# A change to a kernel

A Trainium2 kernel in raw Bass. Each change is traced through the code before it is run; then its result is given, and at the end why.

## The inputs

From the reference program:

~~~python
kernel_name = 'mk_recurrent_d1_jaxref_r8_2f2a8e'
~~~

The reference program's inputs, by name, type and shape:

~~~text
L0_attn_hidden_states: float32 [4, 256, 512]
L0_attn_W_in: float32 [2048, 512]
L0_attn_conv_w: float32 [1024, 4]
L0_attn_conv_b: float32 [1024]
L0_attn_Wx: float32 [64, 1024]
L0_attn_dt_ln_w: float32 [32]
L0_attn_b_ln_w: float32 [16]
L0_attn_c_ln_w: float32 [16]
L0_attn_Wdt: float32 [1024, 32]
L0_attn_dt_bias: float32 [1024]
L0_attn_A: float32 [1024, 16]
L0_attn_D_param: float32 [1024]
L0_attn_W_out: float32 [512, 1024]
L0_ffn_gate_w: float32 [8, 512]
L0_ffn_gate_b: float32 [8]
L0_ffn_expert_w: float32 [8, 512, 512]
L0_ffn_expert_b: float32 [8, 512]
~~~

## The kernel

This version passes the check below. Parts that the changes do not touch are left out, as marked.

~~~python
import concourse.bass as bass
from concourse import mybir
from contextlib import ExitStack
F32 = mybir.dt.float32
U32 = mybir.dt.uint32
ALU = mybir.AluOpType
ACT = mybir.ActivationFunctionType
AX = mybir.AxisListType
P = 128
BATCHES, STEPS, HID = 4, 256, 512
CHAN, STATES, TAPS, RANK = 1024, 16, 4, 32
SSM = RANK + 2 * STATES
EXPERTS = 8
TOKENS = BATCHES * STEPS
TT = TOKENS // P
TB = STEPS // P
KT = HID // P
JT = CHAN // P
UNITS = BATCHES * JT
NC = 4
CH = STATES // NC
CW = NC * STEPS
CHUNKS = UNITS * CH
GJ = 4
GW = TB * CHAN // GJ
ETILES = TT + EXPERTS - 1
SLOTS = ETILES * P
LN_EPS, RMS_EPS = 1e-5, 1e-6
PAIRS = UNITS // 2
BP = JT // 2
R_STATE, R_U, R_DELTA, R_YD = 6, 12, 4, 16
POOLED = 1
PRODUCT_AHEAD = 3
C_ID, C_TRI, C_ONE = 0, P, 2 * P
C_GRP = 3 * P
C_IOTA = C_GRP + SSM
C_IOTA8 = C_IOTA + EXPERTS
C_STEP = C_IOTA8 + EXPERTS
C_TILE = C_STEP + EXPERTS
C_MASK = C_TILE + ETILES
C_ALL = C_MASK + EXPERTS * TT
V_TAP, V_CB, V_DTB, V_D, V_A = 0, TAPS, TAPS + 1, TAPS + 2, TAPS + 3
V_ALL = V_A + STATES
SUM = 2
POOLED_UNITS = (1, 3, 4, 5, 6, 8, 10, 11, 12, 13, 14, 16, 17, 18, 19, 21, 22, 23, 24, 26, 27, 29, 30, 31)
B_LOAD_AT = ((26, 28, 29, 29), (29, 30, 27, 29), (30, 31, 27, 31))
AT = {
# ... lines 48 to 91 left out
FIRST = ("UA", "OA", "G", "LG", "XM", "FG", "BE", "E", "CH", "DP", "DE", "XS", "X", "XR", "B", "OF", "D", "OL",
         "XP", "OM", "XN", "UC", "XT", "BL", "OQ", "SU", "EV", "GA", "DX", "RO", "U", "RP", "DW", "T", "RT", "LN",
         "SC", "O", "OP", "BA", "TA", "DM", "Y", "XA", "OR")
LAST = CHUNKS + SUM + 3
# ... lines 96 to 121 left out
def timetable():
    at = {q: [] for q in range(-1, LAST + 1)}
    def put(q, *task):
        at[q].append(task)
    at[-1] = [("LN", 0), ("LN", 1), ("LF", 0), ("LF", 1), ("T", 0), ("T", 1), ("TA", 0), ("TA", 1),
              ("LN", 2), ("LN", 3), ("LF", 2), ("LF", 3),
              ("U", 0), ("UA", 0), ("UC", 0), ("U", 1), ("UA", 1), ("UC", 1), ("SU", 0),
              ("U", 2), ("UA", 2), ("UC", 2), ("SU", 1), ("U", 3), ("UA", 3), ("UC", 3), ("T", 2), ("T", 3), ("SU", 2),
              ("TA", 2), ("TA", 3), ("SU", 3),
              ("LN", 4), ("LN", 5), ("LF", 4), ("LF", 5), ("X", 0), ("XS", 0), ("XM", 0), ("XR", 0),
              ("T", 4), ("T", 5), ("LG", 0), ("LG", 1),
              ("XP", 0), ("TA", 4), ("TA", 5), ("XN", 0), ("LN", 6), ("LN", 7), ("LF", 6), ("CL", 0),
              ("D", 0), ("BB", 0), ("DX", 0), ("DP", 0), ("DW", 0), ("DM", 0)]
    at[0] = [("T", 6), ("TA", 6), ("LG", 2), ("LG", 3), ("LG", 4), ("LG", 5), ("LG", 6), ("T", 7), ("TA", 7), ("G", 0, 0)]
    at[1] = [("GA", 0, 0), ("LG", 7), ("G", 0, 1)]
    at[2] = [("GA", 0, 1)]
    for kind, steps in AT.items():
        for task, q in zip(tasks_of(kind), steps):
            put(q, *task)
    for q in range(1, LAST + 1):
        at[q].sort(key=lambda t: FIRST.index("SU" if t[0] in ("SG", "SF") else t[0]))
    return at
TIMES = timetable()
PLAN = [(q, TIMES[q]) for q in range(-1, LAST + 1)]
ORDER = [t for _, ts in PLAN for t in ts]
PE_KINDS = ("T", "U", "X", "XM", "D", "G", "RT", "XT", "E", "B", "O", "OP")
JOBS = [t for t in ORDER if t[0] in PE_KINDS]
SPARE_BANKS = {("U", 2): "yp", ("U", 3): "wp", ("T", 2): "dA0 low", ("T", 3): "dA0 high", ("T", 5): "dA1 low"}
WARM = (3, 1)
BANK, BEFORE_IN_BANK, _had = {}, {}, [None, None]
for _t in JOBS:
    if _t in SPARE_BANKS:
        continue
    _b = 1 - BANK[("OP", 0)] if ("OP", 0) in BANK else len(BANK) % 2
    BANK[_t], BEFORE_IN_BANK[_t], _had[_b] = _b, _had[_b], _t
def pooled(q):
    return q % CH == POOLED and q // CH in POOLED_UNITS
def b_loads(b, c):
    return 16 * (b if c == 0 else b + 1)
def on_vector(chunks):
    return chunks - on_gpsimd(chunks)
def on_gpsimd(chunks):
    return sum(map(pooled, range(chunks)))
def ordinal(task):
    return [t for t in ORDER if t[0] == task[0]].index(task)
def ssm_moe_program(nc, x, w_u, w_g, chan, w_x, w_dt, norm_w, gate_b, gate_w, exp_w, exp_b, w_out, consts, out):
    xs = nc.dram_tensor("tokens_by_expert", (SLOTS, HID), F32, kind="Internal").ap()
    ys = nc.dram_tensor("expert_rows", (SLOTS, HID), F32, kind="Internal").ap()
    bc = nc.dram_tensor("bc_by_state", (BATCHES, 2 * STATES * STEPS), F32, kind="Internal").ap()
    ctx = ExitStack()
    with ctx:
        def sb(name, shape, dt=F32):
            return ctx.enter_context(nc.sbuf_tensor(name, shape, dt))
        def pb(name, shape):
            return ctx.enter_context(nc.psum_tensor(name, shape, F32))
        def sem(name):
            return ctx.enter_context(nc.semaphore(name))
        cst = sb("cst", [P, C_ALL])
        ident = cst[:, C_ID:C_ID + P]
        ch = sb("ch", [P, JT, V_ALL])
        rw = sb("rw", [P, EXPERTS])
# ... lines 183 to 193 left out
        ur = sb("ur", [P, R_U, STEPS])
        dl = sb("dl", [P, R_DELTA, STEPS])
        spx = sb("spx", [P, 2 * STEPS])
        ud = sb("ud", [P, 2, STEPS])
        wsb = sb("wsb", [P, 2 * STEPS])
        st = sb("st", [P, R_STATE, CW])
        bb = sb("bb", [P, STATES * STEPS])
# ... lines 201 to 209 left out
        xr = sb("xr", [P, TB, HID])
# ... lines 211 to 216 left out
        NE = EXPERTS * TT
        at, scratch = 0, {}
# ... lines 219 to 222 left out
        eq, cnt, tot, inc, lg, oneh, big = (scratch[n] for n in ("eq", "cnt", "tot", "inc", "lg", "oneh", "big"))
        s8 = scratch["s8"].rearrange("p (a e) -> p a e", e=EXPERTS)
        slot = sb("slot", [P, TT], U32)
        ek = sb("ek", [P, ETILES], U32)
        dA = [pb(f"dA{s}", [P, CW]) for s in range(2)]
        wp = pb("wp", [P, 2 * STEPS])
# ... lines 229 to 245 left out
        exp_done, wb_done, pb_done, scan_done, cm_done, nsum_done = (sem(n) for n in (
            "exp_done", "wb_done", "pb_done", "scan_done", "cm_done", "nsum_done"))
        filled = {n: sem(f"filled_{n}") for n in PE_KINDS + ("LG", "BL", "OR", "OQ", "OL")}
        freed = {n: sem(f"freed_{n}") for n in PE_KINDS[:-1] + ("LG", "BL")}
# ... lines 250 to 252 left out
        silu_u, silu_g, silu_f, ud_done = sem("silu_u"), sem("silu_g"), sem("silu_f"), sem("ud_done")
        sq_done, ms_done = sem("sq_done"), sem("ms_done")
        rms_log, rms_done = sem("rms_log"), sem("rms_done")
        spx_done, spe_done, spl_done = sem("spx_done"), sem("spe_done"), sem("spl_done")
        dt_half, abs_half, relu_half, exp_half, log_half, delta_half, w_half = (sem(n) for n in (
            "dt_half", "abs_half", "relu_half", "exp_half", "log_half", "delta_half", "w_half"))
        b_spread, b_copied = sem("b_spread"), sem("b_copied")
        delta_done, w_done, wp_done = sem("delta_done"), sem("w_done"), sem("wp_done")
        y_taken = sem("y_taken")
        oneh_done, routed = sem("oneh_done"), sem("routed")
        out_done, tail_mul, tail_done, chain = sem("out_done"), sem("tail_mul"), sem("tail_done"), sem("chain")
        last_half = sem("last_half")
        block = ctx.enter_context(nc.Block())
        def state(q):
            return st[:, q % R_STATE, :].rearrange("p (n t) -> p n t", n=NC)
        def bank(task):
            if task in SPARE_BANKS:
                return {"wp": wp, "yp": yp, "dA0 low": dA[0][:, 0:2 * STEPS], "dA0 high": dA[0][:, 2 * STEPS:4 * STEPS],
                        "dA1 low": dA[1][:, 0:2 * STEPS]}[SPARE_BANKS[task]]
            return mp[BANK[task]]
        def pair(ring, p, size):
            at = 2 * p % size
            return ring[:, at:at + 2, :].rearrange("p u t -> p (u t)")
        last_pair = wp[:, 0:STEPS], dA[0][:, 0:STEPS]
        def rows_of(b, tt):
            return fg[:, tt, :] if b < 2 else gt[:, 0, b - 2, tt * HID:(tt + 1) * HID]
        @block.sync
        def _(sp):
            def x_tile(t):
                return x[t * P:(t + 1) * P, :]
# ... lines 283 to 292 left out
            def store_bc(b):
                sp.wait_ge(freed["XM"], b + 1)
                sp.dma_start(bc[b].rearrange("(s t) -> s t", t=STEPS), nt[RANK:SSM, :]).then_inc(s_bc, 16)
            def load_bc(b, c, which):
                sp.wait_ge(s_bc, 16 * (b + 1))
                last = CH * JT * b - CH + c
                if which == 0:
                    if b:
                        sp.wait_ge(wb_done, on_vector(last + 1))
                    if b and c == POOLED:
                        sp.wait_ge(pb_done, on_gpsimd(last + 1))
                    src = bc[b, c * CW:(c + 1) * CW]
                    sp.dma_start(bb[:, c * CW:(c + 1) * CW], src.partition_broadcast(P)).then_inc(l_b[c], 16)
                else:
                    if b:
                        sp.wait_ge(cm_done, last + 1)
                    src = bc[b, (CH + c) * CW:(CH + c + 1) * CW]
                    sp.dma_start(cb[:, c * CW:(c + 1) * CW], src.partition_broadcast(P)).then_inc(l_c[c], 16)
            def load_expert_tokens(k):
                if k == 0:
                    sp.wait_ge(s_scat, 16 * TT)
                if k >= 2:
                    sp.wait_ge(filled["XT"], k - 1)
                sp.dma_start(xg[:, k % 2, :], xs[k * P:(k + 1) * P, :]).then_inc(l_xg[k % 2], 16)
            def load_expert_weights(k):
                s = k % 2
                if k == 0:
                    sp.wait_ge(s_scat, 16 * TT)
                    sp.wait_ge(freed["T"], TT)
                if k >= 2:
                    sp.wait_ge(filled["E"], k - 1)
                    sp.wait_ge(freed["E"], k - 1)
                e = sp.value_load(ek[0:1, k:k + 1], min_val=0, max_val=EXPERTS - 1)
                sp.dma_start(ew[:, s, :, :], exp_w[bass.ds(e, 1), :, :, :].rearrange("o p k h -> (o p) k h")).then_inc(l_e[s], 16)
                sp.dma_start(ebr[:, s, :], exp_b[bass.ds(e, 1), :].broadcast_to([P, HID])).then_inc(l_e[s], 16)
            def store_expert_tile(k):
                sp.wait_ge(freed["E"], k + 1)
                sp.dma_start(ys[k * P:(k + 1) * P, :], yr[:, :]).then_inc(s_ys, 16)
            def load_residual(b, tt):
                if b:
                    sp.wait_ge(s_out[tt], 16 * b)
                else:
                    sp.wait_ge(s_zero, 16)
                sp.dma_start(xr[:, tt, :], x_tile(TB * b + tt)).then_inc(l_xr[tt], 16)
            store_bc(0)
            for c, which in ((1, 0), (2, 0), (0, 1), (3, 0), (1, 1), (2, 1), (3, 1)):
                load_bc(0, c, which)
            for q, tasks in PLAN[1:]:
                b, r = divmod(q, CH * JT)
                for c in range(CH):
                    if b + 1 < BATCHES and r == B_LOAD_AT[b][c]:
                        load_bc(b + 1, c, 0)
                if 1 <= b < BATCHES and r < CH:
                    load_bc(b, r, 1)
                for t in tasks:
# ... lines 348 to 366 left out
                    if t[0] == "OA":
                        _, ob, tt = t
                        sp.wait_ge(out_done, TB * ob + tt + 1)
                        row = (TB * ob + tt) * P
                        sp.dma_start(out[row:row + P, :], xr[:, tt, :]).then_inc(s_out[tt], 16)
                    if t[0] == "O" and t[1] and t[2:] == (0, 0):
                        load_residual(t[1], 0)
# ... lines 374 to 377 left out
            for tt, done in ((1, tail_done), (0, out_done)):
                sp.wait_ge(done, 1 if tt else TB * (BATCHES - 1) + 1)
                row = (TB * (BATCHES - 1) + tt) * P
                sp.dma_start(out[row:row + P, :], xr[:, tt, :]).then_inc(s_out[tt], 16)
            for tt in range(TB):
                sp.wait_ge(s_out[tt], 16 * BATCHES)
        @block.gpsimd
        def _(pool):
            pool.memset(half[:, :], -0.5).then_inc(const_half, 1)
            pool.wait_ge(const_half, 1)
            def product(q):
                i, c = divmod(q, CH)
                pool.wait_ge(l_b[c], b_loads(i // JT, c))
                pool.wait_ge(w_done, i // 2 + 1)
                if q >= R_STATE:
                    pool.wait_ge(nsum_done, q - R_STATE + 1)
                nc.gpsimd.tensor_tensor(state(q), wsb[:, (i % 2) * STEPS:(i % 2 + 1) * STEPS].unsqueeze(1).broadcast_to([P, NC, STEPS]),
                                        bb[:, c * CW:(c + 1) * CW].rearrange("p (n t) -> p n t", n=NC),
                                        ALU.mult).then_inc(pb_done, 1)
            for q, tasks in PLAN:
                if 0 <= q < CHUNKS - 1:
# ... lines 399 to 401 left out
                    nc.gpsimd.tensor_tensor(st[:, q % R_STATE, :], st[:, q % R_STATE, :], cb[:, c * CW:(c + 1) * CW],
                                            ALU.mult).then_inc(cm_done, 1)
                    if q == 0:
                        pool.wait_ge(zeroed, 1)
                        pool.dma_start(xs.rearrange("(k p) h -> p k h", p=P),
                                       xr[:, 0:1, :].broadcast_to([P, ETILES, HID])).then_inc(s_zero, 16)
                    if pooled(q + PRODUCT_AHEAD) and q + PRODUCT_AHEAD < CHUNKS:
                        product(q + PRODUCT_AHEAD)
                for t in tasks:
# ... lines 411 to 414 left out
                    if t[0] == "DP":
                        p = t[1]
                        if p == 0:
                            pool.wait_ge(log_half, 1)
                            pool.wait_ge(relu_half, 1)
                            nc.gpsimd.tensor_tensor(dl[:, 0, :], dl[:, 0, :], spx[:, 0:STEPS], ALU.add).then_inc(delta_half, 1)
                            pool.wait_ge(spl_done, 1)
                            pool.wait_ge(freed["D"], 1)
                            nc.gpsimd.tensor_tensor(dl[:, 1, :], dl[:, 1, :], spx[:, STEPS:2 * STEPS], ALU.add).then_inc(delta_done, 1)
                            continue
                        pool.wait_ge(spl_done, p + 1)
                        pool.wait_ge(freed["D"], p + 1)
                        d = pair(dl, p, R_DELTA)
                        nc.gpsimd.tensor_tensor(d, d, spx[:, :], ALU.add).then_inc(delta_done, 1)
                    if t[0] == "DW":
                        p = t[1]
                        if p == 0:
                            pool.wait_ge(delta_done, 1)
                            pool.wait_ge(silu_u, 1)
                            nc.gpsimd.tensor_tensor(wsb[:, STEPS:2 * STEPS], dl[:, 1, :], ur[:, 1, :], ALU.mult).then_inc(w_done, 1)
                            continue
                        pool.wait_ge(delta_done, p + 1)
                        pool.wait_ge(silu_u, p + 1)
                        if p:
                            pool.wait_ge(wp_done, p)
                            pool.wait_ge(pb_done, on_gpsimd(2 * CH * p))
                        nc.gpsimd.tensor_tensor(wsb[:, :], pair(dl, p, R_DELTA), pair(ur, p, R_U), ALU.mult).then_inc(w_done, 1)
                    if t[0] == "SC":
                        if t[1] == 0:
                            pool.wait_ge(routed, 1)
# ... lines 445 to 460 left out
                    if t[0] == "OA":
                        _, b, tt = t
                        pool.wait_ge(freed["O"], 2 * (TB * b + tt + 1))
                        pool.wait_ge(l_xr[tt], 16 * (b + 1))
                        nc.gpsimd.tensor_tensor(xr[:, tt, :], xr[:, tt, :], rows_of(b, tt), ALU.add).then_inc(out_done, 1)
                    if t[0] == "OF":
                        pool.wait_ge(tail_mul, 1)
                        pool.wait_ge(l_xr[0], 16 * BATCHES)
                        nc.gpsimd.tensor_tensor(xr[:, 0, :], xr[:, 0, :], rows_of(BATCHES - 1, 0), ALU.add).then_inc(out_done, 1)
        @block.scalar
        def _(act):
            act.dma_start(cst[:, :], consts).then_inc(l_cst, 16)
            act.dma_start(ch[:, :, :], chan).then_inc(l_ch, 16)
            act.dma_start(wx[:, :, :], w_x).then_inc(l_wx, 16)
            act.dma_start(lnw[:, :], norm_w).then_inc(l_lnw, 16)
            act.dma_start(wdt[:, :], w_dt).then_inc(l_wdt, 16)
            act.dma_start(gw[:, :, :], gate_w).then_inc(l_gw, 16)
            act.dma_start(rw[:, :], gate_b.broadcast_to([P, EXPERTS])).then_inc(l_rw, 16)
            nc.scalar.preload_act_table_set("silu_and_others")
            act.wait_ge(l_ch, 16)
            def exps(q):
                i, c = divmod(q, CH)
                j = i % JT
                if q < 2:
                    act.wait_ge(cleared, q + 1)
                if q == 0:
                    act.wait_ge(delta_half, 1)
                elif c == 0:
                    act.wait_ge(delta_done, i // 2 + 1)
                if q >= 2:
                    act.wait_ge(scan_done, q - 1)
                for n in range(NC):
                    at = V_A + NC * c + n
                    last = nc.scalar.activation(dA[q % 2][:, n * STEPS + 1:(n + 1) * STEPS], dl[:, i % R_DELTA, 1:STEPS],
                                                ACT.Exp, scale=ch[:, j, at:at + 1])
                last.then_inc(exp_done, 1)
            def skip(i):
                act.wait_ge(silu_u, i // 2 + 1)
                if i >= 2:
                    act.wait_ge(nsum_done, CH * (i - 2) + 1)
                j = i % JT
                nc.scalar.activation(ud[:, i % 2, :], ur[:, i % R_U, :], ACT.Copy,
                                     scale=ch[:, j, V_D:V_D + 1]).then_inc(ud_done, 1)
            def softplus_in(h, m, abs_done, relu_done):
                s = spx[:, h * STEPS:(h + 1) * STEPS]
                nc.scalar.activation(s, m, ACT.Abs, bias=ch[:, h, V_DTB:V_DTB + 1]).then_inc(abs_done, 1)
                nc.scalar.activation(dl[:, h, :], m, ACT.Relu, bias=ch[:, h, V_DTB:V_DTB + 1]).then_inc(relu_done, 1)
            def softplus_out(h, abs_done, exp_done, log_done):
                s = spx[:, h * STEPS:(h + 1) * STEPS]
                act.wait_ge(abs_done, 1)
                nc.scalar.activation(s, s, ACT.Exp, scale=-1.0).then_inc(exp_done, 1)
                act.wait_ge(exp_done, 1)
                nc.scalar.activation(s, s, ACT.Ln, bias=1.0).then_inc(log_done, 1)
            def softplus_first_half():
                act.wait_ge(dt_half, 1)
                softplus_in(0, bank(("D", 0))[:, 0:STEPS], abs_half, relu_half)
                softplus_out(0, abs_half, exp_half, log_half)
                act.wait_ge(filled["D"], 1)
                softplus_in(1, wp[:, 0:STEPS], spx_done, freed["D"])
            def softplus_second_half():
                softplus_out(1, spx_done, spe_done, spl_done)
            def table(name):
                nc.scalar.preload_act_table_set(name)
            silus = ("SU", "SG", "SF")
            for q, tasks in PLAN:
                if 0 <= q < CHUNKS:
                    if q == 0:
                        exps(0)
                        softplus_second_half()
                    if q + 1 < CHUNKS:
                        exps(q + 1)
                        if q == 0:
                            skip(0)
                        if (q + 1) % CH == 0:
                            skip((q + 1) // CH)
                for at, t in enumerate(tasks):
                    n = ordinal(t)
                    if t == ("DX", 0):
                        softplus_first_half()
# ... lines 540 to 549 left out
                                             ).then_inc(freed["T"], 1)
                    if t[0] == "UA":
                        p = t[1]
                        if p >= R_U // 2:
                            before = p - R_U // 2
                            act.wait_ge(w_done, before + 1)
                            if before == 0:
                                act.wait_ge(wp_done, 1)
                            act.wait_ge(ud_done, 2 * before + 2)
                            act.wait_ge(filled["X"], before // BP + 1)
                        for h in range(2):
                            j = (2 * p + h) % JT
                            last = nc.scalar.activation(ur[:, (2 * p + h) % R_U, :], m[:, h * STEPS:(h + 1) * STEPS],
                                                        ACT.Identity, scale=ch[:, j, TAPS - 1:TAPS],
                                                        bias=ch[:, j, V_CB:V_CB + 1])
                        last.then_inc(ua_done, 1)
                    if t[0] == "XS":
                        b = t[1]
                        if b >= 1:
                            act.wait_ge(freed["XM"], b)
                            act.wait_ge(filled["D"], BP * b)
                            act.wait_ge(s_bc, 16 * b)
                        nc.scalar.activation(sq[:, :], m[0:SSM, 0:STEPS], ACT.Square).then_inc(sq_done, 1)
                        nc.scalar.activation(nt[:, :], m[0:SSM, 0:STEPS], ACT.Copy).then_inc(freed["X"], 1)
                    if t[0] == "XP":
                        act.wait_ge(ms_done, n + 1)
# ... lines 576 to 578 left out
                    if t[0] == "GA":
# ... lines 580 to 583 left out
                        nc.scalar.activation(gt[:, b % 2, tt, col:col + GW], m[:, 0:GW],
                                             ACT.Copy).then_inc(freed["G"], 1)
                    if t[0] == "XA":
                        if n:
                            act.wait_ge(filled["E"], n)
                        nc.scalar.activation(xgt[:, :, :], m[:, 0:KT * P].rearrange("p (k c) -> p k c", k=KT),
                                             ACT.Copy).then_inc(freed["XT"], 1)
                    if t[0] == "BA":
                        p = t[1]
                        if 2 * p >= R_YD:
                            act.wait_ge(filled["O"], 2 * TB * (p // BP - 1))
                        nc.scalar.activation(pair(yd, p, R_YD), m[:, 0:2 * STEPS], ACT.Copy).then_inc(freed["B"], 1)
                    if t[0] == "BE":
                        act.wait_ge(filled["BL"], t[1] + 1)
# ... lines 598 to 617 left out
                    if t[0] == "DX":
                        p = t[1]
                        if p >= R_DELTA // 2:
                            act.wait_ge(exp_done, 2 * CH * (p - 1))
                            act.wait_ge(w_done, p - 1)
                        if p:
                            act.wait_ge(delta_done, p)
                        for func in (ACT.Abs, ACT.Relu):
                            for h in range(2):
# ... lines 627 to 633 left out
                    if t[0] == "DM" and t[1]:
                        p = t[1]
                        act.wait_ge(w_done, p + 1)
                        act.wait_ge(wb_done, on_vector(2 * CH * p))
                        nc.scalar.activation(wp[:, :], wsb[:, :], ACT.Copy).then_inc(wp_done, 1)
                    if t[0] == "DE":
                        p = t[1]
# ... lines 641 to 645 left out
        def _(dve):
            links = [0]
            def link(ins):
                links[0] += 1
                ins.then_inc(chain, 1)
                dve.wait_ge(chain, links[0])
            nc.vector.memset(xr[:, 0, :], 0.0).then_inc(zeroed, 1)
            def clear(s):
                nc.vector.memset(dA[s][:, :].rearrange("p (n t) -> p n t", n=NC)[:, :, 0:1], 0.0).then_inc(cleared, 1)
            def product(q):
                i, c = divmod(q, CH)
                if q // (CH * JT) == 0 and c == 0:
                    dve.wait_ge(b_copied, 1)
                else:
                    dve.wait_ge(l_b[c], b_loads(i // JT, c))
                if i == 0:
                    dve.wait_ge(w_half, 1)
                else:
                    dve.wait_ge(wp_done, i // 2 + 1)
                if q >= R_STATE:
                    dve.wait_ge(nsum_done, q - R_STATE + 1)
                nc.vector.tensor_tensor(state(q), wp[:, (i % 2) * STEPS:(i % 2 + 1) * STEPS].unsqueeze(1).broadcast_to([P, NC, STEPS]),
                                        bb[:, c * CW:(c + 1) * CW].rearrange("p (n t) -> p n t", n=NC),
                                        ALU.mult).then_inc(wb_done, 1)
            def scan(q):
                dve.wait_ge(exp_done, q + 1)
                if pooled(q):
                    dve.wait_ge(pb_done, on_gpsimd(q + 1))
                else:
                    dve.wait_ge(wb_done, on_vector(q + 1))
                nc.vector.tensor_tensor_scan(st[:, q % R_STATE, :], dA[q % 2][:, :], st[:, q % R_STATE, :], 0.0,
                                             ALU.mult, ALU.add).then_inc(scan_done, 1)
            def last_c():
                q, c = CHUNKS - 1, CH - 1
                dve.wait_ge(l_c[c], 16 * BATCHES)
                dve.wait_ge(scan_done, CHUNKS)
                for h in range(2):
                    cols = slice(h * CW // 2, (h + 1) * CW // 2)
                    s = st[:, q % R_STATE, cols]
                    nc.vector.tensor_tensor(s, s, cb[:, c * CW:(c + 1) * CW][:, cols], ALU.mult).then_inc(last_half, 1)
            def layernorm(t):
                dve.wait_ge(l_x[t], 16)
                link(nc.vector.bn_stats(stats[:, t, :], xn[:, t, :]))
                link(nc.vector.bn_aggr(mv[:, t, :], stats[:, t, :]))
                nc.vector.tensor_scalar(mv[:, t, 1:2], mv[:, t, 1:2], LN_EPS, None, ALU.add).then_inc(var_done, 1)
            def normalise(t):
                dve.wait_ge(rstd_done, t + 1)
                nc.vector.tensor_scalar(xn[:, t, :], xn[:, t, :], mv[:, t, 0:1], rstd[:, t:t + 1],
                                        ALU.subtract, ALU.mult).then_inc(xn_done, 1)
            def conv(p, m):
                dve.wait_ge(ua_done, p + 1)
# ... lines 697 to 708 left out
            def choose(m):
                def v(a):
                    return a[:, :].rearrange("p (t e) -> p t e", e=EXPERTS)
                def by_expert(a):
                    return a.unsqueeze(1).broadcast_to([P, TT, EXPERTS])
                def by_tile(a):
                    return a.unsqueeze(2).broadcast_to([P, TT, EXPERTS])
                nc.vector.tensor_tensor(v(lg), m[:, 0:NE].rearrange("p (t e) -> p t e", e=EXPERTS),
                                        by_expert(rw[:, :]), ALU.add).then_inc(freed["LG"], 1)
                dve.wait_ge(freed["LG"], 1)
                link(nc.vector.tensor_reduce(s8[:, 0, :], v(lg), AX.X, ALU.max))
                link(nc.vector.tensor_tensor(v(eq), v(lg), by_tile(s8[:, 0, :]), ALU.is_equal))
                link(nc.vector.scalar_tensor_tensor(out=v(eq), in0=v(eq), scalar=-float(EXPERTS),
                                                    in1=by_expert(cst[:, C_IOTA8:C_IOTA8 + EXPERTS]),
                                                    op0=ALU.mult, op1=ALU.add))
                link(nc.vector.tensor_reduce(s8[:, 1, :], v(eq), AX.X, ALU.min))
                nc.vector.tensor_tensor(v(oneh), by_expert(cst[:, C_IOTA:C_IOTA + EXPERTS]), by_tile(s8[:, 1, :]),
                                        ALU.is_equal).then_inc(oneh_done, 1)
            def route(m):
                nc.vector.tensor_copy(cnt[:, :], m[:, 0:2 * NE]).then_inc(freed["RT"], 1)
                dve.wait_ge(freed["RT"], 1)
                et = "p (e t) -> p e t"
                link(nc.vector.tensor_copy(tot[:, :].rearrange(et, e=EXPERTS),
                                           cnt[:, NE:2 * NE].rearrange("p (t e) -> p e t", e=EXPERTS)))
                link(nc.vector.tensor_tensor_scan(inc[:, :], cst[:, C_MASK:C_MASK + NE], tot[:, :], 0.0,
                                                  ALU.mult, ALU.add))
                link(nc.vector.tensor_tensor(tot[:, :], inc[:, :], tot[:, :], ALU.subtract))
                count = inc[:, :].rearrange(et, e=EXPERTS)[:, :, TT - 1:TT].broadcast_to([P, EXPERTS, TT])
                steps = cst[:, C_STEP:C_STEP + TT].unsqueeze(1).broadcast_to([P, EXPERTS, TT])
                link(nc.vector.tensor_tensor(eq[:, :].rearrange(et, e=EXPERTS), count, steps, ALU.is_gt))
                link(nc.vector.tensor_reduce(s8[:, 2, :], eq[:, :].rearrange(et, e=EXPERTS), AX.X, ALU.add))
                link(nc.vector.tensor_tensor_scan(s8[:, 3, :], cst[:, C_ONE:C_ONE + EXPERTS], s8[:, 2, :], 0.0,
                                                  ALU.mult, ALU.add))
                link(nc.vector.tensor_tensor(s8[:, 4, :], s8[:, 3, :], s8[:, 2, :], ALU.subtract))
                link(nc.vector.tensor_scalar(s8[:, 4, :], s8[:, 4, :], float(P), None, ALU.mult))
            def place():
                te = "p (t e) -> p t e"
                rank = eq[:, :].rearrange(te, e=EXPERTS)
                link(nc.vector.tensor_tensor(rank, cnt[:, 0:NE].rearrange(te, e=EXPERTS),
                                             tot[:, :].rearrange("p (e t) -> p t e", e=EXPERTS), ALU.add))
                link(nc.vector.tensor_tensor(rank, rank, s8[:, 4, :].unsqueeze(1).broadcast_to([P, TT, EXPERTS]), ALU.add))
                link(nc.vector.tensor_tensor(eq[:, :], eq[:, :], oneh[:, :], ALU.mult))
                link(nc.vector.tensor_reduce(s8[:, 5, :], rank, AX.X, ALU.add))
                link(nc.vector.tensor_copy(slot[:, :], s8[:, 5, :]))
                cmp = big[:, :].rearrange("p (k e) -> p k e", e=EXPERTS)
                link(nc.vector.tensor_tensor(cmp, s8[:, 3, :].unsqueeze(1).broadcast_to([P, ETILES, EXPERTS]),
                                             cst[:, C_TILE:C_TILE + ETILES].unsqueeze(2).broadcast_to([P, ETILES, EXPERTS]),
                                             ALU.is_le))
                link(nc.vector.tensor_reduce(lg[:, 0:ETILES], cmp, AX.X, ALU.add))
                nc.vector.tensor_scalar(ek[:, :], lg[:, 0:ETILES], float(EXPERTS - 1), None, ALU.min).then_inc(routed, 1)
            def copy_first_b():
                dve.wait_ge(b_spread, 1)
                nc.vector.tensor_copy(bb[:, 0:CW], dA[1][:, :]).then_inc(b_copied, 1)
                dve.wait_ge(b_copied, 1)
                clear(1)
            def first_w(unit, delta, done):
                dve.wait_ge(delta, 1)
                dve.wait_ge(silu_u, 1)
                dve.wait_ge(freed["D"], 1)
                nc.vector.tensor_tensor(wp[:, unit * STEPS:(unit + 1) * STEPS], dl[:, unit, :], ur[:, unit, :],
                                        ALU.mult).then_inc(done, 1)
            for q, tasks in PLAN:
                if 0 <= q < CHUNKS:
                    if q == 0:
                        product(0)
                    scan(q)
                    if q == 0:
                        normalise(TT - 1)
                        product(1)
                        first_w(1, delta_done, wp_done)
                    if q + 2 < CHUNKS and not pooled(q + 2):
                        product(q + 2)
                    if q == CHUNKS - 1:
                        last_c()
                for t in tasks:
                    n = ordinal(t)
# ... lines 785 to 789 left out
                        layernorm(t[1])
                    if t[0] == "LF":
                        normalise(t[1])
                    if t[0] == "CL":
                        dve.wait_ge(freed["T"], 4)
                        clear(0)
                    if t[0] == "BB":
                        copy_first_b()
                    if t[0] == "UC":
                        if n == 0:
                            dve.wait_ge(l_ch, 16)
                        conv(n, m)
                    if t[0] == "XR":
                        nc.vector.tensor_scalar(sq[:, :], m[0:SSM, 0:STEPS], RMS_EPS, None, ALU.add).then_inc(ms_done, 1)
                    if t[0] == "XN":
                        if n == 0:
# ... lines 806 to 815 left out
                        nc.vector.scalar_tensor_tensor(out=nt[:, :], in0=r, scalar=lnw[:, 0:1], in1=nt[:, :],
                                                       op0=ALU.mult, op1=ALU.mult).then_inc(freed["XM"], 1)
                    if t[0] == "CH":
                        dve.wait_ge(l_cst, 16)
                        dve.wait_ge(l_rw, 16)
                        dve.wait_ge(filled["LG"], TT)
                        choose(logits)
                    if t[0] == "RO":
                        route(m)
                    if t[0] == "RP":
                        place()
                    if t == ("DM", 0):
                        first_w(0, delta_half, w_half)
                    if t[0] == "Y":
                        i = t[1]
                        b, j = divmod(i, JT)
                        dve.wait_ge(nsum_done, CH * (i + 1))
                        dve.wait_ge(silu_g, b + 1)
                        if i >= 2:
                            dve.wait_ge(filled["B"], i // 2)
                        nc.vector.tensor_tensor(ygt[:, i % 2, :, :], ysum, gt[:, b % 2, :, j * P:(j + 1) * P],
                                                ALU.mult).then_inc(y_taken, 1)
                    if t[0] == "EV":
                        if n:
                            dve.wait_ge(s_ys, 16 * n)
                        nc.vector.tensor_tensor(yr[:, :], m[:, 0:HID], ebr[:, n % 2, :],
                                                ALU.add).then_inc(freed["E"], 1)
                    if t[0] == "OM":
                        _, b, tt, h = t
                        cols = slice(h * STEPS, (h + 1) * STEPS)
                        dve.wait_ge(silu_f, min(b, 2) + 1)
                        f = rows_of(b, tt)[:, cols]
                        nc.vector.tensor_tensor(f, m[:, 0:STEPS], f, ALU.mult).then_inc(freed["O"], 1)
                    if t[0] == "OF":
                        dve.wait_ge(silu_f, 3)
                        for tt in range(TB):
                            dve.wait_ge(filled["OL"], tt + 1)
                            f = rows_of(BATCHES - 1, tt)
                            nc.vector.tensor_tensor(f, bank(("OP", tt))[:, 0:HID], f, ALU.mult).then_inc(tail_mul, 1)
                        dve.wait_ge(tail_mul, TB)
                        dve.wait_ge(l_xr[1], 16 * BATCHES)
                        nc.vector.tensor_tensor(xr[:, 1, :], xr[:, 1, :], f, ALU.add).then_inc(tail_done, 1)
        @block.tensor
        def _(pe):
            def mm(o, l, r, start, stop):
                return nc.tensor.matmul(o, l, r, start=start, stop=stop, skip_group_check=True)
            def flip(o, src, start=True, stop=True):
                return nc.tensor.matmul(o, src, ident, is_transpose=True, start=start, stop=stop, skip_group_check=True)
            def sum_states(q):
                i, c = divmod(q, CH)
                if c == 0:
                    pe.wait_ge(ud_done, i + 1)
                    if i:
                        pe.wait_ge(y_taken, i)
                    else:
                        pe.wait_ge(freed["LG"], 1)
                    for tt in range(TB):
                        flip(ysum[:, tt, :], ud[:, i % 2, tt * P:(tt + 1) * P], start=(tt == 0), stop=False)
                if q < CHUNKS - 1:
                    pe.wait_ge(cm_done, q + 1)
                for n in range(NC):
                    if q == CHUNKS - 1 and n % (NC // 2) == 0:
                        pe.wait_ge(last_half, n // (NC // 2) + 1)
                    for tt in range(TB):
                        at = n * STEPS + tt * P
                        last = flip(ysum[:, tt, :], st[:, q % R_STATE, at:at + P], start=False,
                                    stop=(c == CH - 1 and n == NC - 1))
                last.then_inc(nsum_done, 1)
            def warm(count):
                for _ in range(count):
                    mm(yp[:, 0:2 * P], ident, cst[:, 0:2 * P], True, True)
            pe.wait_ge(l_cst, 16)
            warm(WARM[0])
            for q, tasks in PLAN:
# ... lines 890 to 892 left out
                for t in tasks:
                    if t[0] == "BB":
                        pe.wait_ge(freed["T"], 6)
                        for n in range(NC):
                            row = cst[0:SSM, C_ID + RANK + n:C_ID + RANK + n + 1].broadcast_to([SSM, P])
                            last = mm(dA[1][:, n * STEPS:(n + 1) * STEPS], row, nt[:, :], True, True)
                        last.then_inc(b_spread, 1)
                        continue
                    if t[0] not in filled:
                        continue
                    n = ordinal(t)
                    if t in BANK:
                        before = BEFORE_IN_BANK[t]
                        if before:
                            pe.wait_ge(freed[before[0]], ordinal(before) + 1)
                        m = bank(t)
                    if t in SPARE_BANKS:
# ... lines 910 to 938 left out
                    if t[0] == "D":
                        p = t[1]
                        b = p // BP
                        if n == 0:
                            pe.wait_ge(l_wdt, 16)
                        pe.wait_ge(freed["XM"], b + 1)
                        for h in range(2):
                            j = (2 * p + h) % JT
# ... lines 947 to 970 left out
                    if t[0] == "RT":
                        pe.wait_ge(oneh_done, 1)
                        mm(m[:, 0:NE], cst[:, C_TRI:C_TRI + P], oneh[:, :], True, True)
                        last = mm(m[:, NE:2 * NE], cst[:, C_ONE:C_ONE + P], oneh[:, :], True, True)
# ... lines 975 to 998 left out
                    if t[0] == "BL":
                        h = t[1]
                        pe.wait_ge(y_taken, UNITS - 1 + h)
                        if h == 0:
                            pe.wait_ge(wb_done, on_vector(CHUNKS))
                        else:
                            pe.wait_ge(scan_done, CHUNKS - 1)
# ... lines 1006 to 1042 left out
def kernel(**inputs):
# ... lines 1044 to 1047 left out
    def tiled(a, tiles):
        return a.reshape(tiles, P, -1).transpose(1, 0, 2)
# ... lines 1050 to 1069 left out
    args = [nc.dram_tensor(k, v.shape, mybir.dt.from_np(v.dtype), kind="ExternalInput").ap() for k, v in arrays.items()]
    out = nc.dram_tensor("out", (TOKENS, HID), F32, kind="ExternalOutput").ap()
# ... lines 1072 to 1075 left out
~~~

## The check

Each version is built for the chip and then run in the instruction-level simulator with its race detector on. The run must end, and the outputs must be finite and agree with the reference within bounds. A version can fail by a data race, a semaphore race, a deadlock, NaN or inf, wrong values, a read of memory that it has not written, or a refusal by the build. The simulator fills memory that was never written with NaN and refuses most reads of bytes that still belong to an earlier tile.

## Change 1, to the kernel above

~~~diff
--- before.py
+++ after.py
@@ -128,11 +128,11 @@
               ("U", 0), ("UA", 0), ("UC", 0), ("U", 1), ("UA", 1), ("UC", 1), ("SU", 0),
               ("U", 2), ("UA", 2), ("UC", 2), ("SU", 1), ("U", 3), ("UA", 3), ("UC", 3), ("T", 2), ("T", 3), ("SU", 2),
               ("TA", 2), ("TA", 3), ("SU", 3),
-              ("LN", 4), ("LN", 5), ("LF", 4), ("LF", 5), ("X", 0), ("XS", 0), ("XM", 0), ("XR", 0),
-              ("T", 4), ("T", 5), ("LG", 0), ("LG", 1),
+              ("LN", 4), ("LN", 5), ("LF", 4), ("LF", 5), ("X", 0), ("WU", 0), ("XS", 0), ("XM", 0), ("XR", 0),
+              ("T", 4), ("T", 5), ("WU", 1),
               ("XP", 0), ("TA", 4), ("TA", 5), ("XN", 0), ("LN", 6), ("LN", 7), ("LF", 6), ("CL", 0),
               ("D", 0), ("BB", 0), ("DX", 0), ("DP", 0), ("DW", 0), ("DM", 0)]
-    at[0] = [("T", 6), ("TA", 6), ("LG", 2), ("LG", 3), ("LG", 4), ("LG", 5), ("LG", 6), ("T", 7), ("TA", 7), ("G", 0, 0)]
+    at[0] = [("T", 6), ("TA", 6), ("LG", 0), ("LG", 1), ("LG", 2), ("LG", 3), ("LG", 4), ("LG", 5), ("LG", 6), ("T", 7), ("TA", 7), ("G", 0, 0)]
     at[1] = [("GA", 0, 0), ("LG", 7), ("G", 0, 1)]
     at[2] = [("GA", 0, 1)]
     for kind, steps in AT.items():
@@ -148,6 +148,7 @@
 JOBS = [t for t in ORDER if t[0] in PE_KINDS]
 SPARE_BANKS = {("U", 2): "yp", ("U", 3): "wp", ("T", 2): "dA0 low", ("T", 3): "dA0 high", ("T", 5): "dA1 low"}
 WARM = (3, 1)
+WARM_BY_NORMS = (2, 5)
 BANK, BEFORE_IN_BANK, _had = {}, {}, [None, None]
 for _t in JOBS:
     if _t in SPARE_BANKS:
@@ -157,7 +158,7 @@
 def pooled(q):
     return q % CH == POOLED and q // CH in POOLED_UNITS
 def b_loads(b, c):
-    return 16 * (b if c == 0 else b + 1)
+    return 16 * (b + 1)
 def on_vector(chunks):
     return chunks - on_gpsimd(chunks)
 def on_gpsimd(chunks):
@@ -256,7 +257,7 @@
         spx_done, spe_done, spl_done = sem("spx_done"), sem("spe_done"), sem("spl_done")
         dt_half, abs_half, relu_half, exp_half, log_half, delta_half, w_half = (sem(n) for n in (
             "dt_half", "abs_half", "relu_half", "exp_half", "log_half", "delta_half", "w_half"))
-        b_spread, b_copied = sem("b_spread"), sem("b_copied")
+        b_spread = sem("b_spread")
         delta_done, w_done, wp_done = sem("delta_done"), sem("w_done"), sem("wp_done")
         y_taken = sem("y_taken")
         oneh_done, routed = sem("oneh_done"), sem("routed")
@@ -335,7 +336,7 @@
                     sp.wait_ge(s_zero, 16)
                 sp.dma_start(xr[:, tt, :], x_tile(TB * b + tt)).then_inc(l_xr[tt], 16)
             store_bc(0)
-            for c, which in ((1, 0), (2, 0), (0, 1), (3, 0), (1, 1), (2, 1), (3, 1)):
+            for c, which in ((1, 0), (2, 0), (0, 1), (3, 0), (0, 0), (1, 1), (2, 1), (3, 1)):
                 load_bc(0, c, which)
             for q, tasks in PLAN[1:]:
                 b, r = divmod(q, CH * JT)
@@ -435,6 +436,8 @@
                             continue
                         pool.wait_ge(delta_done, p + 1)
                         pool.wait_ge(silu_u, p + 1)
+                        if p == 1:
+                            pool.wait_ge(wb_done, 1)
                         if p:
                             pool.wait_ge(wp_done, p)
                             pool.wait_ge(pb_done, on_gpsimd(2 * CH * p))
@@ -521,6 +524,10 @@
                 softplus_out(1, spx_done, spe_done, spl_done)
             def table(name):
                 nc.scalar.preload_act_table_set(name)
+            def copy_first_w():
+                act.wait_ge(w_half, 1)
+                act.wait_ge(w_done, 1)
+                nc.scalar.activation(wp[:, :], wsb[:, :], ACT.Copy).then_inc(wp_done, 1)
             silus = ("SU", "SG", "SF")
             for q, tasks in PLAN:
                 if 0 <= q < CHUNKS:
@@ -530,6 +537,7 @@
                     if q + 1 < CHUNKS:
                         exps(q + 1)
                         if q == 0:
+                            copy_first_w()
                             skip(0)
                         if (q + 1) % CH == 0:
                             skip((q + 1) // CH)
@@ -654,18 +662,20 @@
                 nc.vector.memset(dA[s][:, :].rearrange("p (n t) -> p n t", n=NC)[:, :, 0:1], 0.0).then_inc(cleared, 1)
             def product(q):
                 i, c = divmod(q, CH)
-                if q // (CH * JT) == 0 and c == 0:
-                    dve.wait_ge(b_copied, 1)
+                if q == 0:
+                    dve.wait_ge(b_spread, 1)
                 else:
                     dve.wait_ge(l_b[c], b_loads(i // JT, c))
-                if i == 0:
+                if q == 0:
                     dve.wait_ge(w_half, 1)
                 else:
                     dve.wait_ge(wp_done, i // 2 + 1)
                 if q >= R_STATE:
                     dve.wait_ge(nsum_done, q - R_STATE + 1)
-                nc.vector.tensor_tensor(state(q), wp[:, (i % 2) * STEPS:(i % 2 + 1) * STEPS].unsqueeze(1).broadcast_to([P, NC, STEPS]),
-                                        bb[:, c * CW:(c + 1) * CW].rearrange("p (n t) -> p n t", n=NC),
+                w = wp if q else wsb
+                rows = bb[:, c * CW:(c + 1) * CW] if q else dA[1][:, :]
+                nc.vector.tensor_tensor(state(q), w[:, (i % 2) * STEPS:(i % 2 + 1) * STEPS].unsqueeze(1).broadcast_to([P, NC, STEPS]),
+                                        rows.rearrange("p (n t) -> p n t", n=NC),
                                         ALU.mult).then_inc(wb_done, 1)
             def scan(q):
                 dve.wait_ge(exp_done, q + 1)
@@ -713,17 +723,15 @@
                     return a.unsqueeze(1).broadcast_to([P, TT, EXPERTS])
                 def by_tile(a):
                     return a.unsqueeze(2).broadcast_to([P, TT, EXPERTS])
-                nc.vector.tensor_tensor(v(lg), m[:, 0:NE].rearrange("p (t e) -> p t e", e=EXPERTS),
-                                        by_expert(rw[:, :]), ALU.add).then_inc(freed["LG"], 1)
-                dve.wait_ge(freed["LG"], 1)
-                link(nc.vector.tensor_reduce(s8[:, 0, :], v(lg), AX.X, ALU.max))
-                link(nc.vector.tensor_tensor(v(eq), v(lg), by_tile(s8[:, 0, :]), ALU.is_equal))
-                link(nc.vector.scalar_tensor_tensor(out=v(eq), in0=v(eq), scalar=-float(EXPERTS),
+                score = m[:, 0:NE].rearrange("p (t e) -> p t e", e=EXPERTS)
+                link(nc.vector.tensor_tensor(score, score, by_expert(rw[:, :]), ALU.add))
+                link(nc.vector.tensor_reduce(s8[:, 0, :], score, AX.X, ALU.max))
+                link(nc.vector.tensor_tensor(score, score, by_tile(s8[:, 0, :]), ALU.is_equal))
+                link(nc.vector.scalar_tensor_tensor(out=score, in0=score, scalar=-float(EXPERTS),
                                                     in1=by_expert(cst[:, C_IOTA8:C_IOTA8 + EXPERTS]),
                                                     op0=ALU.mult, op1=ALU.add))
-                link(nc.vector.tensor_reduce(s8[:, 1, :], v(eq), AX.X, ALU.min))
-                nc.vector.tensor_tensor(v(oneh), by_expert(cst[:, C_IOTA:C_IOTA + EXPERTS]), by_tile(s8[:, 1, :]),
-                                        ALU.is_equal).then_inc(oneh_done, 1)
+                link(nc.vector.tensor_reduce(s8[:, 1, :], score, AX.X, ALU.min))
+                nc.vector.tensor_tensor(v(oneh), score, by_tile(s8[:, 1, :]), ALU.is_equal).then_inc(oneh_done, 1)
             def route(m):
                 nc.vector.tensor_copy(cnt[:, :], m[:, 0:2 * NE]).then_inc(freed["RT"], 1)
                 dve.wait_ge(freed["RT"], 1)
@@ -756,26 +764,20 @@
                                              ALU.is_le))
                 link(nc.vector.tensor_reduce(lg[:, 0:ETILES], cmp, AX.X, ALU.add))
                 nc.vector.tensor_scalar(ek[:, :], lg[:, 0:ETILES], float(EXPERTS - 1), None, ALU.min).then_inc(routed, 1)
-            def copy_first_b():
-                dve.wait_ge(b_spread, 1)
-                nc.vector.tensor_copy(bb[:, 0:CW], dA[1][:, :]).then_inc(b_copied, 1)
-                dve.wait_ge(b_copied, 1)
-                clear(1)
-            def first_w(unit, delta, done):
-                dve.wait_ge(delta, 1)
+            def first_w():
+                dve.wait_ge(delta_half, 1)
                 dve.wait_ge(silu_u, 1)
-                dve.wait_ge(freed["D"], 1)
-                nc.vector.tensor_tensor(wp[:, unit * STEPS:(unit + 1) * STEPS], dl[:, unit, :], ur[:, unit, :],
-                                        ALU.mult).then_inc(done, 1)
+                nc.vector.tensor_tensor(wsb[:, 0:STEPS], dl[:, 0, :], ur[:, 0, :], ALU.mult).then_inc(w_half, 1)
             for q, tasks in PLAN:
                 if 0 <= q < CHUNKS:
                     if q == 0:
                         product(0)
+                        dve.wait_ge(wb_done, 1)
+                        clear(1)
                     scan(q)
                     if q == 0:
                         normalise(TT - 1)
                         product(1)
-                        first_w(1, delta_done, wp_done)
                     if q + 2 < CHUNKS and not pooled(q + 2):
                         product(q + 2)
                     if q == CHUNKS - 1:
@@ -793,8 +795,6 @@
                     if t[0] == "CL":
                         dve.wait_ge(freed["T"], 4)
                         clear(0)
-                    if t[0] == "BB":
-                        copy_first_b()
                     if t[0] == "UC":
                         if n == 0:
                             dve.wait_ge(l_ch, 16)
@@ -825,7 +825,7 @@
                     if t[0] == "RP":
                         place()
                     if t == ("DM", 0):
-                        first_w(0, delta_half, w_half)
+                        first_w()
                     if t[0] == "Y":
                         i = t[1]
                         b, j = divmod(i, JT)
@@ -851,10 +851,11 @@
                         for tt in range(TB):
                             dve.wait_ge(filled["OL"], tt + 1)
                             f = rows_of(BATCHES - 1, tt)
-                            nc.vector.tensor_tensor(f, bank(("OP", tt))[:, 0:HID], f, ALU.mult).then_inc(tail_mul, 1)
+                            m = bank(("OP", tt))[:, 0:HID]
+                            nc.vector.tensor_tensor(m if tt else f, m, f, ALU.mult).then_inc(tail_mul, 1)
                         dve.wait_ge(tail_mul, TB)
                         dve.wait_ge(l_xr[1], 16 * BATCHES)
-                        nc.vector.tensor_tensor(xr[:, 1, :], xr[:, 1, :], f, ALU.add).then_inc(tail_done, 1)
+                        nc.vector.tensor_tensor(xr[:, 1, :], m, xr[:, 1, :], ALU.add).then_inc(tail_done, 1)
         @block.tensor
         def _(pe):
             def mm(o, l, r, start, stop):
@@ -868,7 +869,7 @@
                     if i:
                         pe.wait_ge(y_taken, i)
                     else:
-                        pe.wait_ge(freed["LG"], 1)
+                        pe.wait_ge(oneh_done, 1)
                     for tt in range(TB):
                         flip(ysum[:, tt, :], ud[:, i % 2, tt * P:(tt + 1) * P], start=(tt == 0), stop=False)
                 if q < CHUNKS - 1:
@@ -897,6 +898,10 @@
                             row = cst[0:SSM, C_ID + RANK + n:C_ID + RANK + n + 1].broadcast_to([SSM, P])
                             last = mm(dA[1][:, n * STEPS:(n + 1) * STEPS], row, nt[:, :], True, True)
                         last.then_inc(b_spread, 1)
+                        continue
+                    if t[0] == "WU":
+                        pe.wait_ge(freed["U"], 3)
+                        warm(WARM_BY_NORMS[t[1]])
                         continue
                     if t[0] not in filled:
                         continue
~~~

### Trace

1. The hunks in order:
 - `timetable`: adds ("WU",0) and ("WU",1) and moves ("LG",0),("LG",1) from step -1 to step 0.
 - New `WARM_BY_NORMS`. `b_loads` becomes `16 * (b + 1)` for every c. `b_copied` goes.
 - SP: adds load (0,0) of `bb[:, 0:CW]`.
 - Pool `DW` 1: adds a wait on `wb_done` 1.
 - ACT: `copy_first_w` writes `wp` and increments `wp_done`.
 - DVE `product`: chunk 0 reads `wsb` and `dA[1]`.
 - `choose` works in place in the logits PSUM and drops `freed["LG"]`.
 - `copy_first_b` goes, `clear(1)` moves into q = 0, and `first_w` writes only `wsb[:, 0:STEPS]`.
 - `OF` for tile 1 multiplies in PSUM.
 - PE: `sum_states` waits on `oneh_done`, and a WU branch calls `warm`.

2. WU. `warm` writes `yp[:, 0:2 * P]`, and ("U",2) also uses yp. Could it overwrite U 2 before it is read? `pe.wait_ge(freed["U"], 3)` covers U 0, 1 and 2, since the bank rule counts `freed` once per ordinal. DVE meets UC 2 before LN 4 and nothing of WU lies ahead of it, so PE is not stuck. Both WU tasks precede LG 0 in `ORDER`. The wait on `freed["LG"]` before ysum suggested that logits share this bank, and LG 0 and 1 now follow the warming, so no logit is overwritten. Matmuls complete in program order, per the Trainium skill's page "TensorE: Matmul & The Clock Gate". "WU" is absent from `FIRST`, but only steps from 1 on are sorted. It is not in `filled`, and its branch stands before that test.

3. LG in step 0. LG 7 is still last, at step 1, and `CH` still waits `filled["LG"], TT`. The matmul lines of LG are left out. LG 0 remains the first LG, and U 2 left bits set in that bank before too.

4. `choose`. Each in-place step has one PSUM input, fp32 out, and the other input from `rw`, `s8` or `cst` in SBUF; all are legal. Every step but the last goes through `link`, which waits for its own completion. Values: the score becomes 1 or 0, then `-8*eq + iota8`; the eight iota8 entries are distinct, so the minimum names one column. The old code compared that minimum with iota; the new one compares the score with the minimum, which selects the same first maximum. Are `eq` or `lg` needed later? `route` writes `eq` with `is_gt` before reading it, and `place` writes `lg[:, 0:ETILES]` before `ek` reads it.

5. Who writes the logits' bank during `choose`? `sum_states(0)` writes ysum. It now waits `oneh_done` 1, incremented by the last reader of score. That increment comes from the same `CH` task as the old one and `choose` waits on nothing of PE after LG 7, so no cycle is added. No printed wait on `freed["LG"]` remains.

6. Chunk 0's B rows. PE task BB waits `freed["T"], 6`, fills all of `dA[1]`, then increments `b_spread`. `product(0)` waits for that and reads `dA[1][:, :]`: in0 is SBUF `wsb`, in1 is PSUM, one PSUM input. Its 1024 columns have the same n, t order as `bb`. Could `clear(1)` hit the bytes being read? `dve.wait_ge(wb_done, 1)` stands between. Could ACT's `exps(1)` overwrite `dA[1]`? It waits `cleared` 2, which only `clear(1)` supplies after `clear(0)`. `exps(0)` writes the other two banks, `dA[0]`.

7. Start-up waits, followed for a cycle.
 - ACT in DX 0 finishes the first half; Pool's DP 0 gives `delta_half`; DVE's DM 0 gives `w_half`; `product(0)` runs and `clear(1)` follows.
 - ACT at q = 0: `exps(0)` needs `delta_half` and `cleared` 1; `softplus_second_half` gives `spl_done`; Pool makes `delta_done` 1, then DW 0 makes `w_done` 1.
 - ACT `exps(1)` passes at `cleared` 2. `copy_first_w` passes at `w_half` 1 and `w_done` 1, then gives `wp_done` 1.
 - DVE `scan(0)` needs `exp_done` 1, then `product(1)` needs `wp_done` 1.
 Chunk 1 is not pooled, as unit 0 is not in `POOLED_UNITS`. No step waits on a later one.

8. The bytes of `wsb`. DVE writes 0:256, Pool writes 256:512, disjoint. The copy reads both after both semaphores. `product(0)` reads the DVE half after waiting `w_half` 1, so the same-engine read is fenced. Pool's DW 1 rewrites all 512 columns: `wp_done` 1 covers the copy, the new `wb_done` 1 covers `product(0)`, and `pb_done` on_gpsimd(8) = 1 covers pooled chunk 5.

9. The bytes of `wp`. ACT read `wp[:, 0:STEPS]` in `softplus_in(1)`. Does `copy_first_w` overwrite it too early? Abs gives `spx_done`, waited in the second half. Relu gives `freed["D"]`, which Pool waits before `delta_done`, ahead of `w_done`. Both reads are over. DM 1 later waits `wb_done` on_vector(8) = 7, so DVE's readers of the copy are finished. `wp_done` still counts 1, 2, and so on.

10. Reuse of `ur` and `dl`. UA 6 waits `w_done` 1 and `wp_done` 1; the latter implies `w_half`, so DVE's read of `ur[:, 0, :]` is over. DX 2 waits `exp_done` 8, which lies after ACT itself passed `w_half` in `copy_first_w`.

11. `bb[:, 0:CW]`. The new load waits `s_bc` 16 and no printed line writes those bytes in batch 0 otherwise. The first reader is `product(4)`, at `l_b[0]` >= 16. For batch 1, `load_bc(1,0,0)` waits on_vector(29), after readers that already waited for the first load; `product(32)` waits 32. Batch 3 waits 64, matching four loads. One load at a time uses the semaphore, as the skill's DMA page asks.

12. `OF`. Tile 0 still writes f and gives `tail_mul` 1 for Pool. Tile 1 writes its own OP bank, which is the other bank than OP 0's, after `filled["OL"]` 2. The add waits `tail_mul` 2 and takes PSUM `m` and SBUF `xr`. Pool reads only tile 0's row, so tile 1's unchanged f is missed by nobody. `f` stays in SBUF.

13. Left out are conv, the LG matmuls and scratch sizes; nothing rests on a guess at them. The riskiest new access is `product(0)` reading `dA[1]` beside `clear(1)` and `exps(1)`, closed by `dve.wait_ge(wb_done, 1)` and the `cleared` wait. The second is the reuse of `wsb`, closed by the new Pool wait. No fault was found; the version is expected to pass.

Verdict before the run: it passes the check (chance of passing: 88 in 100).

### Result

The version passed the check. It also gave the right result on a Trainium2 chip.

## Why change 1 passed

A near version was refused by the build:

~~~text
AssertionError: tensor_tensor: in0 and in1 cannot both be in PSUM; an instruction reads at most one non-scalar input from PSUM (copy one to SBUF first)
  line 1074, in kernel: ssm_moe_program(nc, *args, out)
  line 650, in ssm_moe_program: @block.vector
  line 771, in _: product(0)
  line 673, in product: nc.vector.tensor_tensor(state(q), wp[:, (i % 2) * STEPS:(i % 2 + 1) * STEPS].unsqueeze(1).broadcast_to([P, NC, STEPS]),
~~~

From that version to this one (the hunks that bear on the fault; 5 others are left out):

~~~diff
--- before.py
+++ after.py
@@ -764,6 +768,5 @@
                 dve.wait_ge(delta_half, 1)
                 dve.wait_ge(silu_u, 1)
-                dve.wait_ge(freed["D"], 1)
-                nc.vector.tensor_tensor(wp[:, 0:STEPS], dl[:, 0, :], ur[:, 0, :], ALU.mult).then_inc(w_half, 1)
+                nc.vector.tensor_tensor(wsb[:, 0:STEPS], dl[:, 0, :], ur[:, 0, :], ALU.mult).then_inc(w_half, 1)
             for q, tasks in PLAN:
                 if 0 <= q < CHUNKS:
~~~

The easiest place to break is `product(0)`. It now takes B's rows straight from PSUM: `rows = bb[:, c * CW:(c + 1) * CW] if q else dA[1][:, :]`. The near version took the other factor from `wp`, also PSUM, and the build refused it: "in0 and in1 cannot both be in PSUM". The message states the rule. The PSUM skill page agrees, and adds that the chip reads a second PSUM input as zeros without an error.

`w = wp if q else wsb` keeps this version legal: chunk 0 reads SBUF `wsb` and PSUM `dA[1]`, and the later chunks whose product is on Vector read PSUM `wp` and SBUF `bb`.

Reading the first product's w from `wsb` and B's rows from `dA[1]` brings its own duties, each met by a line:
- `first_w` writes `wsb[:, 0:STEPS]` and gives `w_half`, which `product(0)` and `copy_first_w` await.
- `copy_first_w` also awaits `w_done`, fills `wp` and gives `wp_done`, which `product(1)` awaits.
- Pool's rewrite of `wsb` at p == 1 awaits `wb_done` 1 for `product(0)`, and `wp_done` 1 for the copy.
- `clear(1)` follows `dve.wait_ge(wb_done, 1)`, and `exps(1)` needs `cleared` 2, so `dA[1]` is not overwritten while it is read.

The near run shows only the operand refusal. What happens without these waits is not run.

The trace in hindsight. The forecast was right. Step 6 decided it: "in0 is SBUF `wsb`, in1 is PSUM, one PSUM input"; steps 7 and 8 closed the semaphores and the reuse of `wsb`. Recounted: chunk 5 is the one pooled chunk among the first 8, so `on_gpsimd(8)` is 1 and `on_vector(8)` is 7; batch 3 awaits 64 after four loads.

No step about the kernel's behaviour is shown false, but step 13's "nothing rests on a guess at them" claims too much. Step 2 takes `freed["U"]` to be given by the left-out lines of `conv`. Steps 2 and 3 inferred the sharing of the logits' bank from a wait, with the allocation and the LG matmuls left out; step 4 rested on left-out constants for iota8. The pass and the right result on the chip settle these doubts for this version as a whole.

To carry over. When a change removes a staging copy and feeds a Vector instruction straight from PSUM, check the memory of its other tensor input for that very trip; if that input moves to an SBUF buffer, check that the buffer's next writer waits for the new reader.
